# A change to a kernel

A Trainium2 kernel in raw Bass. Each change is traced through the code before it is run; then its result is given, and at the end why.

## The inputs

From the reference program:

~~~python
kernel_name = 'mk_seq_postln_d1_jaxref_r4_5ff5ba'
~~~

The reference program's inputs, by name, type and shape:

~~~text
L0_attn_x: float32 [4, 1024, 512]
L0_attn_wq: float32 [512, 512]
L0_attn_bq: float32 [512]
L0_attn_wk: float32 [512, 512]
L0_attn_bk: float32 [512]
L0_attn_wv: float32 [512, 512]
L0_attn_bv: float32 [512]
L0_attn_wo: float32 [512, 512]
L0_attn_bo: float32 [512]
L0_ffn_gate_w: float32 [8, 512]
L0_ffn_w_gate: float32 [8, 256, 512]
L0_ffn_w_up: float32 [8, 256, 512]
L0_ffn_w_down: float32 [8, 512, 256]
L0_ffn_sh_gate: float32 [512, 512]
L0_ffn_sh_up: float32 [512, 512]
L0_ffn_sh_down: float32 [512, 512]
L0_ffn_se_gate_w: float32 [1, 512]
~~~

## The kernel

This version passes the check below. Parts that the changes do not touch are left out, as marked.

~~~python
from contextlib import ExitStack
import concourse.bass as bass
from concourse import mybir
ALU = mybir.AluOpType
ACT = mybir.ActivationFunctionType
AX = mybir.AxisListType
F32 = mybir.dt.float32
F32R = mybir.dt.float32r
BF16 = mybir.dt.bfloat16
I32 = mybir.dt.int32
U32 = mybir.dt.uint32
P = 128
B, S, D = 4, 1024, 512
# ... lines 14 to 25 left out
BLOCK_PRE = HG * TILES * NHALF
# ... lines 27 to 69 left out
def attention(nc, x, xT, wkqT, wvT, woT, bq, bk, bv, bo, x2, passed):
    inv_rows = nc.dram_tensor("inv_rows", (HG, HALF), F32, kind="Internal").ap()
    with ExitStack() as ctx:
        def sb(name, shape, dt=F32):
            return ctx.enter_context(nc.sbuf_tensor(name, shape, dt))
        def sem(name):
            return ctx.enter_context(nc.semaphore(name))
        ident = sb("ident", [P, P])
# ... lines 78 to 187 left out
        def prologue():
            chunks = [(t, c, None) for t in range(KT) for c in range(C)]
            units = [(0, 0, what) for slot in PLAN for what in slot]
            first = len(chunks) // 4
            yield from chunks[:first]
            done = first
            for i, unit in enumerate(units):
                yield unit
                while done < len(chunks) and (done - first) * len(units) <= i * (len(chunks) - first):
# ... lines 197 to 199 left out
        def _(sp):
# ... lines 201 to 207 left out
            def load_x(b, n, pieces):
                for i in pieces:
# ... lines 210 to 214 left out
                    sp.sem_inc(passed_sp, 1)
                    sp.dma_start(stage[:, i % 2, :],
                                 xT[bass.ds(b, 1), :, c, half * HALF:(half + 1) * HALF].rearrange(
                                     "a p t -> (a p) t")).then_inc(x_in[i % 2], 16)
            def spread(n, par, m=None, between={}):
                sp.wait_ge(proj_free, PROJ * (n + 1))
                sp.sem_inc(passed_sp, 1)
                for h in range(HG):
                    if m is not None:
                        sp.wait_ge(scores_ready, HG * (STEPS * (m + 1) - 1) + h + 1)
                        sp.sem_inc(passed_sp, 1)
# ... lines 226 to 238 left out
            def invert(k, first=False):
# ... lines 240 to 244 left out
                sp.sem_inc(passed_sp, 1)
                if not first:
# ... lines 247 to 249 left out
                sp.sem_inc(passed_sp, 1)
# ... lines 251 to 253 left out
            def body(b, m, g, last):
                if g:
                    invert((b * G + g) * NHALF - 1)
                if g == 0:
                    sp.wait_ge(x2_out[7], 16 * (b + 1))
                    sp.sem_inc(passed_sp, 1)
# ... lines 260 to 277 left out
            def tail(b, last=False):
                sp.wait_ge(sum_done, (b + 1) * SUMS)
                sp.sem_inc(passed_sp, 1)
                first = 2 if last else 0
                sp.dma_start(wo[:, first:C, :], woT[:, first:C, :]).then_inc(wo_in, 16)
                invert((b + 1) * G * NHALF - 1)
                for i in range(KT // 2):
                    sp.dma_start(x_nat[:, 2 * i:2 * i + 2, :],
                                 x[bass.ds(b, 1), 2 * i * P:(2 * i + 2) * P, :].rearrange(
# ... lines 287 to 289 left out
            def store(b, t):
                sp.wait_ge(x2_ready, b * KT + t + 1)
                sp.dma_start(x2[bass.ds(b, 1), t * P:(t + 1) * P, :].rearrange("a p d -> (a p) d"),
                             res_of(t)).then_inc(x2_out[t], 16)
            for t in range(KT):
                sp.sem_inc(x2_out[t], 16)
# ... lines 296 to 322 left out
        def _(pool):
            nc.gpsimd.memset(ident[:], 0.0).then_inc(const_set, 1)
            pool.wait_ge(const_set, 1)
            nc.gpsimd.affine_select(out=ident[:], in_=ident[:], compare_op=ALU.not_equal, fill=1.0, base=0,
# ... lines 327 to 339 left out
            def split_w(n):
                for sel in range(2):
                    pool.wait_ge(w_in[sel], 16 * (n - 1))
                    pool.sem_inc(passed, 1)
                    split(wkq_hi[:, sel], wkq_lo[:, sel], stage[:, sel, :].rearrange("p (c o) -> p c o", c=C),
                          w_high, 2 * n + sel + 1, w_split)
            def split_x(b, chunks):
                for i in chunks:
                    c, half = i % C, i // C
                    pool.wait_ge(x_in[i % 2], 16 * ((b - 1) * (CHUNKS // 2) + i // 2 + 1))
                    pool.sem_inc(passed, 1)
# ... lines 351 to 354 left out
            def normalise(b, g, half):
# ... lines 356 to 358 left out
                nc.gpsimd.tensor_tensor(out, out, rinv, ALU.mult).then_inc(ctx_done, 1)
            def add_bo(b):
                for t in range(KT + 1):
                    if t < KT:
                        pool.wait_ge(xnat_in[t // 2], 16 * (b + 1))
                        nc.gpsimd.tensor_tensor(x_nat[:, t, :], x_nat[:, t, :], bo_bc[:],
                                                ALU.add).then_inc(xbias, 1)
                    if t >= 1:
# ... lines 367 to 371 left out
                        nc.gpsimd.tensor_tensor(shift[:, s, :], minus_mean[:, s, :], rstd[:, s, :],
                                                ALU.mult).then_inc(rstd_made, 1)
# ... lines 374 to 381 left out
            def fold(b, loc):
                i, j = loc // FOLD, loc % FOLD
                for h in range(FOLD_POOL):
# ... lines 385 to 391 left out
                    nc.gpsimd.tensor_tensor(acc[:, h, :], probs[:, (loc - 1) % 2, h, :] if j == 1 else acc[:, h, :],
                                            probs[:, loc % 2, h, :], ALU.add).then_inc(folded, 1)
# ... lines 394 to 413 left out
        def _(pe):
            def three(out, terms, first, last):
                for i, (w, m) in enumerate(terms):
                    done = nc.tensor.matmul(out, w, m, start=first and i == 0, stop=last and i == 2)
# ... lines 418 to 426 left out
            def side_unit(b, m, g, kind, u, place):
# ... lines 428 to 430 left out
                if kind == "proj":
# ... lines 432 to 439 left out
                elif kind == "pre":
# ... lines 441 to 449 left out
                elif kind == "row":
                    pe.wait_ge(side_free, at - SIDE_RING + 1)
                    pe.wait_ge(max_made, NHALF * (m + 1) + u + 1)
                    nc.tensor.transpose(bank[0:HG * TILES, 0:P], max_q[:, u * HG * TILES:(u + 1) * HG * TILES],
                                        ident[:]).then_inc(side_ready, 1)
# ... lines 455 to 500 left out
            def batch(b, last):
                for loc in range(BSTEPS):
                    g = loc // STEPS
                    for slot in range(SLOTS):
# ... lines 505 to 508 left out
                        for kind, u, place in side_in(last, loc, slot):
                            side_unit(b, b * G + g, g, kind, u, place)
# ... lines 511 to 557 left out
        def _(act):
# ... lines 559 to 566 left out
            def side_unit(m, g, kind, u, place):
                if kind == "proj" and u % C == C - 1:
# ... lines 569 to 600 left out
            def batch(b, last):
                for loc in range(BSTEPS):
                    g = loc // STEPS
                    for slot in range(SLOTS):
                        if 1 <= loc < BSTEPS - 1:
                            exps(b, loc + 1, slot)
                        for kind, u, place in side_in(last, loc, slot):
                            side_unit(b * G + g, g, kind, u, place)
# ... lines 609 to 628 left out
            with act.Fori(0, B - 1) as b:
                batch(b, False)
                for t in range(KT):
                    norm(b, t)
                    for loc, h in EXPS_BETWEEN.get(t, ()):
# ... lines 634 to 638 left out
        def _(dve):
            def low(n, u, bank, g):
# ... lines 641 to 645 left out
                nc.vector.scalar_tensor_tensor(out=kq[:, LO[sel], half], in0=bank, scalar=bkq[:, sel, g:g + 1],
                                               in1=kq[:, HI[sel], half].bitcast(F32), op0=ALU.add,
                                               op1=ALU.subtract).then_inc(proj_free, 1)
            def side_unit(m, g, kind, u, place):
                at = base_of(m) + place
                bank = ps_side[:, (base_of(g) + place) % SIDE_RING, :]
                if kind == "low":
                    low(m + 2, u, ps_proj, (g + 2) % G)
                elif kind == "pre":
                    dve.wait_ge(side_ready, at + 1)
                    nc.vector.reduce_max(max_half[:, u // 2, u % 2:u % 2 + 1], bank, AX.X).then_inc(side_free, 1)
                    if u % BLOCK_PRE == BLOCK_PRE - 1:
                        n = HG * TILES
                        part = slice(u // BLOCK_PRE * n, (u // BLOCK_PRE + 1) * n)
                        dve.wait_ge(side_free, at + 1)
                        nc.vector.tensor_reduce(out=max_q[:, part], in_=max_half[:, part], axis=AX.X, op=ALU.max,
                                                negate=True).then_inc(max_made, 1)
                elif kind == "row":
# ... lines 664 to 667 left out
            def invert(k, first=False):
                dve.wait_ge(few_in, 16 * HG * (k + 1))
                if not first:
                    dve.wait_ge(rows_out, 16 * k)
                nc.vector.reciprocal(inv_few[:], sum_few[:]).then_inc(inverted, 1)
            def fold(b, loc):
                i, j = loc // FOLD, loc % FOLD
                for h in range(FOLD_POOL, HG):
# ... lines 676 to 682 left out
                    nc.vector.tensor_tensor(acc[:, h, :], probs[:, (loc - 1) % 2, h, :] if j == 1 else acc[:, h, :],
                                            probs[:, loc % 2, h, :], ALU.add).then_inc(folded_dve, 1)
            def batch(b, last):
                for loc in range(BSTEPS):
                    g = loc // STEPS
                    for slot in range(SLOTS):
                        for kind, u, place in side_in(last, loc, slot):
                            side_unit(b * G + g, g, kind, u, place)
# ... lines 691 to 696 left out
            def v_tile(u, t, bank):
                dve.wait_ge(tail_ready, u + 1)
                nc.vector.tensor_tensor(v_sb[:, t, :], bank, bv_bc[:], ALU.add).then_inc(tail_free, 1)
            def o_tile(u, b, t, bank):
# ... lines 701 to 707 left out
                nc.vector.tensor_tensor(res_of(t), bank, x_nat[:, t, :], ALU.add).then_inc(tail_free, 1)
# ... lines 709 to 714 left out
                nc.vector.tensor_scalar(minus_mean[:, t, :], mv[:, t, 0:1], -1.0, None, ALU.mult)
                nc.vector.tensor_scalar(var_eps[:, t, :], mv[:, t, 1:2], EPS, None, ALU.add).then_inc(var_made, 1)
# ... lines 717 to 750 left out
TT = TOKENS // P
E = 8
H = 256
CH = H // P
NT = 2 * TT + E
SLOTS_ALL = NT * P
# ... lines 757 to 768 left out
def scores(nc, x2, shared, stage, rw, weights_hi_lo, route, sgate_all, ident):
    with ExitStack() as ctx:
        def sb(name, shape, dt=F32):
            return ctx.enter_context(nc.sbuf_tensor(name, shape, dt))
        def sem(name):
            return ctx.enter_context(nc.semaphore(name))
# ... lines 775 to 792 left out
        passed = sem("passed_s")
# ... lines 794 to 797 left out
        def _(sp):
            def load_tile(t, s):
                sp.dma_start(x_t[:, s, :], x2[bass.ds(t * P, P), :]).then_inc(x_in[s], 16)
            sp.wait_ge(rw_zero, 1)
            sp.dma_start(rw_raw[:, :, 0:E + 1], rw).then_inc(rw_in, 16)
# ... lines 803 to 825 left out
        def _(pe):
            def turn(q, s):
# ... lines 828 to 832 left out
                for c in range(C):
                    done = nc.tensor.transpose(ps_t[:, s, c * P:(c + 1) * P], x_t[:, s, c * P:(c + 1) * P], ident[:])
# ... lines 835 to 846 left out
            def back(q, g):
# ... lines 848 to 850 left out
                pe.sem_inc(passed, 1)
                for s in range(4):
                    done = nc.tensor.transpose(ps_b[:, s, :], sT[:, g, s * P:(s + 1) * P], ident[0:RW, 0:RW])
                done.then_inc(back_ready, 1)
            def group(q, g, first, last):
                if first:
# ... lines 857 to 861 left out
                if first:
                    pe.wait_ge(rw_split, 1)
                score(q, g)
                if not first:
# ... lines 866 to 870 left out
        def _(act):
# ... lines 872 to 878 left out
            def group(q, g, first, last):
                if first:
# ... lines 881 to 887 left out
            nc.scalar.activation(th[:], route[:, :, E], ACT.Tanh, scale=0.5).then_inc(th_done, 1)
        @block.vector
        def _(dve):
# ... lines 891 to 894 left out
                    dve.wait_ge(t_hi, 4 * q + s + 1)
                    nc.vector.tensor_tensor(xT_lo[:, g, :, s * P:(s + 1) * P],
                                            ps_t[:, s, :].rearrange("p (c t) -> p c t", c=C),
                                            xT_hi[:, g, :, s * P:(s + 1) * P].bitcast(F32),
                                            ALU.subtract).then_inc(t_lo, 1)
            def take(q, g):
                dve.wait_ge(sc_ready, q + 1)
                if not static(q, 2):
                    dve.wait_ge(back_ready, q - 1)
                nc.vector.tensor_copy(sT[:, g, :], ps_s[0:RW, g, :]).then_inc(sc_taken, 1)
            def read(q):
                dve.wait_ge(back_ready, q + 1)
                nc.vector.tensor_copy(route[:, bass.ds(4 * q, 4), :], ps_b[:, :, 0:E + 1]).then_inc(sc_done, 1)
            def group(q, g, first, last):
                if first:
                    low(q, g)
                if not last:
                    low(q + 1, 1 - g)
                take(q, g)
                if not first:
                    read(q - 1)
                if last:
                    read(q)
            dve.wait_ge(rw_high, 1)
            nc.vector.tensor_tensor(rw_lo[:], rw_raw[:], rw_hi[:].bitcast(F32), ALU.subtract).then_inc(rw_split, 1)
            in_groups(dve, group)
            dve.wait_ge(th_done, 1)
# ... lines 922 to 927 stand in the diff
        made = [(COVER + i - 1, False)] if i else []
        if i < COVER:
            made.append((i, True))
        steps.append(made)
    steps.append([(TT - 1, False)])
    order = [what for step in steps for what in step]
    assert sorted(t for t, _ in order) == list(range(TT))
# ... lines 935 to 941 stand in the diff
        def sem(name):
            return ctx.enter_context(nc.semaphore(name))
        def psum(name, shape):
            return ctx.enter_context(nc.psum_tensor(name, shape, F32))
        x_t = sb("x_t", [P, 4, D])
        xT_hi = sb("xT_hi", [P, 2, C, P], F32R)
        xT_lo = sb("xT_lo", [P, 2, C, P], F32R)
        act_g = sb("act_g", [P, 2, D])
        hid = sb("hid", [P, 2, D])
        hT_hi = sb("hT_hi", [P, 2, C, P], F32R)
        hT_lo = sb("hT_lo", [P, 2, C, P], F32R)
        out_t = sb("out_t", [P, 2, D])
        who_all = sb("who_all", [P, NT], I32)
        x_g = sb("x_g", [P, 4, D])
        e_xT = sb("xT_e", [P, 2, C, P])
        e_act = act_g[:, 0, :].rearrange("p (s h) -> p s h", s=2)
        e_hT = act_g[:, 1, :].rearrange("p (s c t) -> p s c t", s=2, c=CH)
        e_hid = hid[:, 0, :].rearrange("p (s h) -> p s h", s=2)
        y_t = sb("y_t", [P, 4, D])
        expert = sb("expert", [P, TT, E])
        tri = sb("tri", [P, P])
        all_ones = sb("all_ones", [P, P])
        token = sb("token", [P, TT], I32)
        spare = y_t[:].rearrange("p s d -> p (s d)")
        tile_start_i = spare[:, 0:NT * E].rearrange("p (n e) -> p n e", e=E).bitcast(I32)
# ... lines 967 to 974 stand in the diff
        col = [sb(f"col{i}", [P, TT]) for i in range(8)]
        cnt = [sb(f"cnt{i}", [P, E]) for i in range(6)]
# ... lines 977 to 982 stand in the diff
        b_t = gu_sb[:, 4:8, 0, :]
        small = who_all[:].bitcast(F32)
        stats = small[:, 0:24].rearrange("p (s a) -> p s a", s=4)
        mv = small[:, 24:32].rearrange("p (s a) -> p s a", s=4)
        minus_mean, var_eps, rstd, shift_by = [small[:, 32 + 4 * i:36 + 4 * i].rearrange("p (s a) -> p s a", s=4)
                                               for i in range(4)]
        minus_half = sb("minus_half_c", [P, 1])
        ps_t = psum("ps_t", [P, 2, D])
        ps_gu = psum("ps_gu", [P, 2, D])
        ps_hts = psum("ps_hts", [P, 2, D])
# ... lines 993 to 998 stand in the diff
        t_lo = sem("t_lo")
        gu_ready = sem("gu_ready")
        silu_done = sem("silu_done")
        hid_done = sem("hid_done")
        ht_ready = sem("ht_ready")
        ht_hi = sem("ht_hi")
        ht_lo = sem("ht_lo")
        d_ready = sem("d_ready")
# ... lines 1007 to 1023 stand in the diff
        eh_ready = sem("eh_ready")
        esilu_done = sem("esilu_done")
        ehid_done = sem("ehid_done")
        eht_ready = sem("eht_ready")
        eht_done = sem("eht_done")
        ey_ready = sem("ey_ready")
        ey_done = sem("ey_done")
        y_out = [sem(f"y_out{i}") for i in range(4)]
        y_in = [sem(f"y_in{i}") for i in range(4)]
        b_in = [sem(f"b_in{i}") for i in range(4)]
        first_added = sem("first_added")
        added = sem("added")
        stats_made = sem("stats_made")
        aggr_made = sem("c_aggr_made")
        var_made = sem("c_var_made")
        rstd_made = sem("c_rstd_made")
        normal = sem("normal")
        out_done = [sem(f"out_done{i}") for i in range(4)]
        block = ctx.enter_context(nc.Block())
        def turns_of(t, s):
            return 4 * (t - s)
        def expert_pipeline(eng, step):
            step(0, 0)
            for s in range(1, 4):
                step(s, s)
            with eng.Fori(1, NT // 4 - 1) as j:
                for s in range(4):
                    step(4 * j + s, s)
            for s in range(4):
                step(NT - 4 + s, s)
        def is_last(t):
            return isinstance(t, int) and t == NT - 1
        @block.sync
        def _(sp):
            def load_tile(t):
                sp.dma_start(x_t[:, t % 4, :], x2[t * P:(t + 1) * P, :]).then_inc(x_in[t % 4], 16)
            def store_base(t):
                sp.wait_ge(base_done, t + 1)
                sp.dma_start(base[t * P:(t + 1) * P, :], out_t[:, t % 2, :]).then_inc(base_out[t % 2], 16)
            def load_base(t):
                sp.dma_start(b_t[:, t % 4, :], base[t * P:(t + 1) * P, :]).then_inc(b_in[t % 4], 16)
            def store(t):
                q = COMBINE_AT[t]
                sp.wait_ge(normal, q + 1)
# ... lines 1068 to 1084 stand in the diff
                    sp.wait_ge(ey_done, t + 1)
                    sp.dma_start(y[bass.ds(t * P, P), :], y_t[:, s, :]).then_inc(y_out[s], 16)
            for i in range(2):
                sp.wait_ge(base_out[i], 16 * (COVER // 2))
            for t in range(4):
                load_base(t)
            for i in range(TT - COVER):
                t = COVER + i
                if i:
                    for done, _ in COMBINE_STEPS[i - 1]:
                        store(done)
                    if t + 3 < TT:
                        sp.wait_ge(base_done, t)
                        load_tile(t + 3)
                if i + 4 < COVER:
                    sp.wait_ge(first_added, COMBINE_AT[i] + 1)
                    load_base(i + 4)
            for step in COMBINE_STEPS[TT - COVER - 1:]:
                for done, _ in step:
                    store(done)
            for s in range(4):
                sp.wait_ge(out_done[s], 16 * (TT // 4))
        @block.gpsimd
        def _(pool):
            n = [0]
            def after(ins):
                n[0] += 1
                ins.then_inc(made, 1)
                pool.wait_ge(made, n[0])
            after(nc.gpsimd.iota(expert_i, [[0, TT], [1, E]], base=0, channel_multiplier=0))
# ... lines 1115 to 1133 stand in the diff
                    pool.wait_ge(et_ready, t - 3)
                    pool.sem_inc(passed, 1)
                nc.gpsimd.indirect_dma_start(
                    x_g[:, t % 4, :], None, x2, bass.IndirectOffsetOnAxis(ap=who_all[:, t:t + 1].bitcast(U32), axis=0),
                ).then_inc(xg_in[t % 4], 16)
            order = sorted(COMBINE_AT, key=COMBINE_AT.get)
            def gather(q):
                for k in range(2):
                    nc.gpsimd.indirect_dma_start(
                        y_g[:, q % 4, k, :], None, y,
                        bass.IndirectOffsetOnAxis(ap=pos[:, k, order[q]:order[q] + 1].bitcast(U32), axis=0),
                    ).then_inc(y_in[q % 4], 16)
            for s in range(4):
                pool.wait_ge(y_out[s], EXPERT_SLOTS)
            pool.sem_inc(passed, 1)
            for q in range(4):
                gather(q)
            for q in range(TT):
                s = q % 4
                pool.wait_ge(var_made, q + 1)
                nc.gpsimd.tensor_tensor(rstd[:, s, :], var_eps[:, s, :], minus_half[:], ALU.pow).then_inc(rstd_made, 1)
                pool.wait_ge(rstd_made, 2 * q + 1)
                nc.gpsimd.tensor_tensor(shift_by[:, s, :], minus_mean[:, s, :], rstd[:, s, :], ALU.mult).then_inc(rstd_made, 1)
                if q + 4 < TT:
                    gather(q + 4)
        @block.tensor
        def _(pe):
            def turn(t):
# ... lines 1162 to 1165 left out
                if t == COVER:
                    pe.wait_ge(et_done, NT)
                for c in range(C):
                    done = nc.tensor.transpose(ps_t[:, t % 2, c * P:(c + 1) * P],
                                               x_t[:, t % 4, c * P:(c + 1) * P], ident[:])
# ... lines 1171 to 1175 left out
            def up(t):
# ... lines 1177 to 1180 left out
                if t == COVER:
                    pe.wait_ge(ehid_done, NT)
# ... lines 1183 to 1187 left out
            def turn_hidden(t):
# ... lines 1189 to 1192 left out
                if t == COVER:
                    pe.wait_ge(eht_done, NT)
                for c in range(C):
                    done = nc.tensor.transpose(ps_ht[:, c * P:(c + 1) * P], hid[:, t % 2, c * P:(c + 1) * P], ident[:])
                done.then_inc(ht_ready, 1)
            def down(t):
# ... lines 1199 to 1202 left out
                if t == COVER:
                    pe.wait_ge(ey_done, NT)
# ... lines 1205 to 1208 left out
            def expert_turn(t, s):
# ... lines 1210 to 1215 left out
                for c in range(C):
                    done = nc.tensor.transpose(ps_t[:, s % 2, c * P:(c + 1) * P], x_g[:, s, c * P:(c + 1) * P], ident[:])
                done.then_inc(et_ready, 1)
            def expert_up(t, s, e):
                pe.wait_ge(et_done, t + 1)
                if not static(t, 2):
                    pe.wait_ge(ehid_done, t - 1)
                elif t == 0:
                    pe.wait_ge(hid_done, COVER)
                for c in range(C):
                    done = nc.tensor.matmul(ps_gu[:, s % 2, :], e_xT[:, s % 2, c, :],
                                            gu_sb[:, bass.ds(e, 1), c, :].rearrange("p a n -> p (a n)"),
                                            start=c == 0, stop=c == C - 1)
                done.then_inc(eh_ready, 1)
            def expert_turn_hidden(t, s):
                pe.wait_ge(ehid_done, t + 1)
                if not static(t, 2):
                    pe.wait_ge(eht_done, t - 1)
                elif t == 0:
                    pe.wait_ge(ht_hi, COVER)
                    pe.wait_ge(ht_lo, COVER)
                for c in range(CH):
                    done = nc.tensor.transpose(ps_hts[:, s % 2, c * P:(c + 1) * P], e_hid[:, s % 2, c * P:(c + 1) * P], ident[:])
                done.then_inc(eht_ready, 1)
            def expert_down(t, s, e):
                pe.wait_ge(eht_done, t + 1)
                if not static(t, 2):
                    pe.wait_ge(ey_done, t - 1)
                elif t == 0:
                    pe.wait_ge(base_done, COVER)
                for c in range(CH):
                    done = nc.tensor.matmul(ps_d[:, s % 2, :], e_hT[:, s % 2, c, :],
# ... lines 1248 to 1253 stand in the diff
                if first:
                    turn(t)
                up(t)
                if not last:
                    turn(t + 1)
                if not first:
                    down(t - 1)
                turn_hidden(t)
            def expert_step(t, s):
                expert_up(t, s, expert_of(t))
                if not is_last(t):
                    expert_turn(t + 1, (s + 1) % 4)
                if not static(t, 1):
                    expert_down(t - 1, (s - 1) % 4, expert_of(t - 1))
                expert_turn_hidden(t, s)
# ... lines 1269 to 1279 stand in the diff
            pe.wait_ge(expert_known, 1)
            expert_pipeline(pe, expert_step)
            turn(COVER)
            expert_down(NT - 1, 3, expert_of(NT - 1))
            for t in range(COVER, TT):
                up(t)
                if t < TT - 1:
                    turn(t + 1)
                if t > COVER:
                    down(t - 1)
                turn_hidden(t)
            down(TT - 1)
        @block.scalar
        def _(act):
            def x_high(t):
                act.wait_ge(t_ready, t + 1)
                if t >= 2:
                    act.wait_ge(gu_ready, t - 1)
                nc.scalar.activation(xT_hi[:, t % 2], ps_t[:, t % 2, :].rearrange("p (c t) -> p c t", c=C),
                                     ACT.Copy).then_inc(t_hi, 1)
            def gate(t):
                act.wait_ge(gu_ready, t + 1)
                if t >= 2:
                    act.wait_ge(hid_done, t - 1)
                nc.scalar.activation(act_g[:, t % 2, :], ps_gu[:, 0, :], ACT.Silu).then_inc(silu_done, 1)
            def h_high(t):
                act.wait_ge(ht_ready, t + 1)
# ... lines 1307 to 1332 left out
            for t in range(COVER):
# ... lines 1334 to 1337 left out
                if t == 1:
                    act.wait_ge(gap_ready, 1)
                    nc.scalar.activation(col[4][:], col[3][:], ACT.Exp).then_inc(exp_done, 1)
# ... lines 1341 to 1356 left out
        def _(dve):
# ... lines 1358 to 1363 left out
            def hidden(t):
# ... lines 1365 to 1367 left out
                nc.vector.tensor_tensor(hid[:, t % 2, :], act_g[:, t % 2, :], ps_gu[:, 1, :],
                                        ALU.mult).then_inc(hid_done, 1)
# ... lines 1370 to 1375 left out
            def finish(t):
# ... lines 1377 to 1381 left out
                nc.vector.scalar_tensor_tensor(out=out_t[:, t % 2, :], in0=ps_d[:, t % 2, :], scalar=sgate_all[:, t:t + 1],
                                               in1=x_t[:, t % 4, :], op0=ALU.mult, op1=ALU.add).then_inc(base_done, 1)
            def expert_hidden(t, s):
# ... lines 1385 to 1387 left out
                nc.vector.tensor_tensor(e_hid[:, s % 2, :], e_act[:, s % 2, :], ps_gu[:, s % 2, H:2 * H],
                                        ALU.mult).then_inc(ehid_done, 1)
            def expert_h_copy(t, s):
# ... lines 1391 to 1393 left out
                nc.vector.tensor_copy(e_hT[:, s % 2], ps_hts[:, s % 2, 0:H].rearrange("p (c t) -> p c t", c=CH)).then_inc(eht_done, 1)
# ... lines 1395 to 1404 left out
            def combine(t, stored):
# ... lines 1406 to 1412 left out
                nc.vector.scalar_tensor_tensor(out=acc[:, s, :], in0=y_g[:, s, 0, :], scalar=weights[:, 0, t:t + 1],
                                               in1=b_t[:, t % 4, :] if stored else out_t[:, t % 2, :],
                                               op0=ALU.mult, op1=ALU.add).then_inc(first_added, 1)
# ... lines 1416 to 1418 left out
                nc.vector.scalar_tensor_tensor(out=res[:, s, :], in0=y_g[:, s, 1, :], scalar=weights[:, 1, t:t + 1],
                                               in1=acc[:, s, :], op0=ALU.mult, op1=ALU.add).then_inc(added, 1)
# ... lines 1421 to 1425 left out
                nc.vector.tensor_scalar(minus_mean[:, s, :], mv[:, s, 0:1], -1.0, None, ALU.mult)
                nc.vector.tensor_scalar(var_eps[:, s, :], mv[:, s, 1:2], EPS, None, ALU.add).then_inc(var_made, 1)
            n = [0]
            def link(ins):
                n[0] += 1
                ins.then_inc(links, 1)
                dve.wait_ge(links, n[0])
            def over_experts(x):
                return x.unsqueeze(2).broadcast_to((P, TT, E))
            v = nc.vector
            def pick(scores, largest, chosen):
                link(v.tensor_reduce(out=largest[:], in_=scores, axis=AX.X, op=ALU.max))
                link(v.tensor_tensor(big[0], scores, over_experts(largest[:]), ALU.is_equal))
                link(v.scalar_tensor_tensor(out=big[0], in0=big[0], scalar=-float(E), in1=expert[:],
                                            op0=ALU.mult, op1=ALU.add))
                link(v.tensor_reduce(out=col[2][:], in_=big[0], axis=AX.X, op=ALU.min))
                link(v.tensor_scalar(col[2][:], col[2][:], float(E), None, ALU.add))
                link(v.tensor_tensor(chosen, expert[:], over_experts(col[2][:]), ALU.is_equal))
            def first_choice():
                dve.wait_ge(made, 3)
                link(v.tensor_copy(expert[:], expert_i))
                link(v.tensor_copy(tile_start, tile_start_i))
                pick(route[:, :, 0:E], col[0], one[:, 0])
            def second_choice():
                link(v.tensor_scalar(big[1], one[:, 0], -3.0e38, None, ALU.mult))
                link(v.tensor_scalar(big[2], one[:, 0], -3.0e38, 3.0e38, ALU.mult, ALU.add))
                link(v.tensor_tensor(big[1], big[1], big[2], ALU.add))
                link(v.tensor_tensor(big[1], route[:, :, 0:E], big[1], ALU.min))
                pick(big[1], col[1], one[:, 1])
                link(v.tensor_tensor(big[4], one[:, 0], one[:, 1], ALU.add))
                v.tensor_tensor(col[3][:], col[1][:], col[0][:], ALU.subtract).then_inc(gap_ready, 1)
                dve.wait_ge(links, n[0])
                v.tensor_scalar(col[5][:], col[2][:], 0.0, None, ALU.mult).then_inc(visits, 1)
            def count():
                dve.wait_ge(exp_done, 1)
                link(v.tensor_scalar(col[6][:], col[4][:], 1.0, None, ALU.add))
                link(v.reciprocal(weights[:, 0, :], col[6][:]))
                link(v.tensor_tensor(weights[:, 1, :], weights[:, 0, :], col[4][:], ALU.mult))
                dve.wait_ge(counted, 1)
                link(v.tensor_copy(big[0], ps_total.rearrange("p (t e) -> p t e", e=E)))
                src, dst = big[0], big[1]
                first = src
                step = 1
                bufs = [big[1], big[2]]
                while step < TT:
                    dst = bufs[0]
                    bufs.reverse()
                    link(v.tensor_tensor(dst[:, step:, :], src[:, step:, :], src[:, :TT - step, :], ALU.add))
                    link(v.tensor_copy(dst[:, :step, :], src[:, :step, :]))
# ... lines 1475 to 1481 stand in the diff
                link(v.tensor_copy(cnt_i[0][:], cnt[0][:]))
                shift = P.bit_length() - 1
                link(v.tensor_scalar(cnt_i[1][:], cnt_i[0][:], shift, None, ALU.logical_shift_right))
                link(v.tensor_copy(cnt[1][:], cnt_i[1][:]))
                link(v.tensor_scalar(cnt[1][:], cnt[1][:], float(P), None, ALU.mult))
                a, others = cnt[1], [cnt[2], cnt[3]]
                step = 1
                while step < E:
                    b = others[0]
                    others.reverse()
                    link(v.tensor_tensor(b[:, step:], a[:, step:], a[:, :E - step], ALU.add))
                    link(v.tensor_copy(b[:, :step], a[:, :step]))
                    a = b
                    step *= 2
                end = a
                link(v.tensor_tensor(cnt[4][:], end[:], cnt[1][:], ALU.subtract))
                link(v.tensor_tensor(big[3], big[3], cnt[4][:].unsqueeze(1).broadcast_to((P, TT, E)), ALU.add))
                for k in range(2):
                    link(v.tensor_tensor(big[5], big[3], one[:, k], ALU.mult))
                    link(v.tensor_reduce(out=col[7][:], in_=big[5], axis=AX.X, op=ALU.add))
                    link(v.tensor_copy(pos[:, k, :], col[7][:]))
                link(v.tensor_scalar(col_i[0][:], pos[:], P - 1, None, ALU.bitwise_and))
# ... lines 1504 to 1517 stand in the diff
                hidden(t)
                if t < COVER - 1:
                    x_low(t + 1)
                if t:
                    finish(t - 1)
                h_low(t)
                if t == 0:
                    second_choice()
                elif t == 1:
# ... lines 1527 to 1532 stand in the diff
            expert_y_copy(NT - 1, 3)
            for i in range(TT - COVER):
                t = COVER + i
                hidden(t)
                if t < TT - 1:
                    x_low(t + 1)
                if i:
                    finish(t - 1)
                h_low(t)
                for what in COMBINE_STEPS[i]:
                    combine(*what)
            finish(TT - 1)
            for what in COMBINE_STEPS[TT - COVER]:
                combine(*what)
# ... lines 1547 to 1553 stand in the diff
        sgate_all = ctx.enter_context(nc.sbuf_tensor("sgate_all", [P, TT], F32))
        weights = ctx.enter_context(nc.sbuf_tensor("weights", [P, 2, TT], F32))
        pos = ctx.enter_context(nc.sbuf_tensor("pos", [P, 2, TT], I32))
        tile_expert = ctx.enter_context(nc.sbuf_tensor("tile_expert", [P, NT], I32))
        ident_set = ctx.enter_context(nc.semaphore("ident_set"))
        with nc.Block() as block:
            @block.gpsimd
            def _(pool):
                nc.gpsimd.memset(ident[:], 0.0).then_inc(ident_set, 1)
                pool.wait_ge(ident_set, 1)
                nc.gpsimd.affine_select(out=ident[:], in_=ident[:], compare_op=ALU.not_equal, fill=1.0, base=0,
                                        pattern=[[-1, P]], channel_multiplier=1).then_inc(ident_set, 1)
                pool.wait_ge(ident_set, 2)
        gu_sb = ctx.enter_context(nc.sbuf_tensor("gu_sb", [P, E, C, 2 * H], F32))
        wd_sb = ctx.enter_context(nc.sbuf_tensor("wd_sb", [P, E, CH, D], F32))
        sgu_hi, sgu_lo = [ctx.enter_context(nc.sbuf_tensor(f"sgu_{i}", [P, C, 2, D], F32R)) for i in ("hi", "lo")]
        sd_hi, sd_lo = [ctx.enter_context(nc.sbuf_tensor(f"sd_{i}", [P, C, D], F32R)) for i in ("hi", "lo")]
        def weights_hi_lo(k, c):
            return (sd_hi[:, c, :], sd_lo[:, c, :]) if k == 2 else (sgu_hi[:, c, k, :], sgu_lo[:, c, k, :])
# ... lines 1573 to 1579 stand in the diff
        attention(nc, x, xT, wkqT, wvT, woT, bq, bk, bv, bo, x2.rearrange("(b s) d -> b s d", b=B), passed)
        moe(nc, x2, shg, shu, shd, rw, wgu, wd, out, passed)
def kernel(L0_attn_x, L0_attn_wq, L0_attn_bq, L0_attn_wk, L0_attn_bk, L0_attn_wv, L0_attn_bv, L0_attn_wo,
           L0_attn_bo, L0_ffn_gate_w, L0_ffn_w_gate, L0_ffn_w_up, L0_ffn_w_down, L0_ffn_sh_gate, L0_ffn_sh_up,
           L0_ffn_sh_down, L0_ffn_se_gate_w):
    import numpy as np
    import concourse.bacc as bacc
    from concourse.bass_utils import run_bass_kernel_spmd
    def array(a):
        return np.ascontiguousarray(np.asarray(a))
    def turned(w):
        w = np.asarray(w)
        return array(w.T.reshape(-1, P, w.shape[0]).transpose(1, 0, 2))
    x = array(L0_attn_x)
    kq = np.stack([turned(L0_attn_wk), turned(L0_attn_wq)])
    arrays = {
        "x": x,
        "xT": array(x.transpose(0, 2, 1).reshape(B, C, P, S).transpose(0, 2, 1, 3)),
        "wkqT": array(kq.reshape(2, P, C, G, P).transpose(3, 1, 0, 2, 4)),
        "wvT": turned(L0_attn_wv),
        "woT": turned(L0_attn_wo),
        "bq": array(np.asarray(L0_attn_bq).reshape(G, P).T),
        "bk": array(np.asarray(L0_attn_bk).reshape(G, P).T),
        "bv": array(L0_attn_bv),
        "bo": array(L0_attn_bo),
        "shg": turned(L0_ffn_sh_gate),
        "shu": turned(L0_ffn_sh_up),
        "shd": turned(L0_ffn_sh_down),
# ... lines 1608 to 1613 left out
    drams = {n: nc.dram_tensor(n, a.shape, F32, kind="ExternalInput").ap() for n, a in arrays.items()}
    out = nc.dram_tensor("out", (TOKENS, D), F32, kind="ExternalOutput").ap()
# ... lines 1616 to 1618 left out
~~~

## The check

Each version is built for the chip and then run in the instruction-level simulator with its race detector on. The run must end, and the outputs must be finite and agree with the reference within bounds. A version can fail by a data race, a semaphore race, a deadlock, NaN or inf, wrong values, a read of memory that it has not written, or a refusal by the build. The simulator fills memory that was never written with NaN and refuses most reads of bytes that still belong to an earlier tile.

## Change 1, to the kernel above

~~~diff
--- before.py
+++ after.py
@@ -922,6 +922,12 @@
             nc.vector.tensor_scalar(sgate_all[:], th[:], 0.5, 0.5, ALU.mult, ALU.add).then_inc(gate_done, 1)
 COVER = 12
 EXPERT_SLOTS = 16 * (NT // 4)
+TABLE_PARTS = 8
+PART = 2 * TT // TABLE_PARTS
+COUNT_COLUMNS_AFTER = 3
+TABLE_AFTER = {3: (0, 1), 4: (2, 3), 5: (4, 5), 6: (6, 7)}
+LOOK_UP_AFTER = {4: (0, 1), 5: (2, 3), 6: (4, 5), 7: (6, 7)}
+WHO_AFTER = 7
 def combine_plan():
     steps = []
     for i in range(TT - COVER):
@@ -935,7 +941,7 @@
     return steps, {t: q for q, (t, _) in enumerate(order)}
 COMBINE_STEPS, COMBINE_AT = combine_plan()
 def feed_forward(nc, x2, sgu_hi, sgu_lo, sd_hi, sd_lo, wgu, wd, base, y, gu_sb, wd_sb, route, sgate_all, weights, pos,
-                 tile_expert, table, ident, out, passed):
+                 tile_expert, ident, out, passed):
     with ExitStack() as ctx:
         def sb(name, shape, dt=F32):
             return ctx.enter_context(nc.sbuf_tensor(name, shape, dt))
@@ -967,8 +973,7 @@
         tile_start = spare[:, NT * E:2 * NT * E].rearrange("p (n e) -> p n e", e=E)
         ends = spare[:, 2 * NT * E:3 * NT * E].rearrange("p (n e) -> p n e", e=E)
         expert_i = spare[:, 3 * NT * E:3 * NT * E + TT * E].rearrange("p (t e) -> p t e", e=E).bitcast(I32)
-        rows = spare[:, 2 * NT * E:2 * NT * E + 4 * TT].rearrange("p (a k t) -> p a k t", a=2, k=2)
-        zero_table = sb("zero_table", [P, NT], I32)
+        rows = spare[:, 3 * NT * E:3 * NT * E + 4 * TT].rearrange("p (a k t) -> p a k t", a=2, k=2)
         spare_too = x_g[:].rearrange("p s (t e) -> p (s t) e", e=E)
         big = [spare_too[:, i * TT:(i + 1) * TT, :] for i in range(6)]
         one = spare_too[:, 6 * TT:8 * TT, :].rearrange("p (k t) e -> p k t e", k=2)
@@ -977,6 +982,9 @@
         cnt_i = [sb(f"cnt_i{i}", [P, E], I32) for i in range(3)]
         col_i = [sb(f"col_i{i}", [P, 2, TT], I32) for i in range(5)]
         te = spare[:, 0:NT]
+        columns = spare[:, 3 * NT * E + 4 * TT:3 * NT * E + 4 * TT + P]
+        in_tile = x_g[:].rearrange("p s d -> p (s d)").rearrange("p (i c m) -> p i c m", i=2, c=PART)
+        of_tile = spare[:, NT * E:NT * E + 2 * PART * NT].rearrange("p (i c n) -> p i c n", i=2, c=PART)
         y_g = gu_sb[:, 0:4, 0:2, :]
         acc = gu_sb[:, 0:4, 2, :]
         res = gu_sb[:, 0:4, 3, :]
@@ -993,6 +1001,7 @@
         ps_d = psum("ps_d", [P, 2, D])
         ps_ht = ps_hts[:, 0, :]
         ps_rank, ps_total = ps_hts[:, 1, 0:TT * E], ps_hts[:, 1, TT * E:2 * TT * E]
+        ps_who, ps_count = ps_hts[:, 1, 0:NT], ps_hts[:, 1, P:2 * P]
         x_in = [sem(f"xt_in{i}") for i in range(4)]
         t_ready = sem("t_ready")
         t_hi = sem("t_hi")
@@ -1007,17 +1016,18 @@
         base_done = sem("base_done")
         base_out = [sem("base_out0"), sem("base_out1")]
         made = sem("made")
-        zeroed = sem("zeroed")
         links = sem("links")
         visits = sem("visits")
         counted = sem("counted")
         gap_ready = sem("gap_ready")
         exp_done = sem("exp_done")
-        placed = sem("placed")
         expert_known = sem("expert_known")
-        scattered = sem("scattered")
+        ranked = sem("ranked")
+        columns_made = sem("columns_made")
+        part_made = sem("part_made")
+        part_read = sem("part_read")
         gu_in = sem("gu_in")
-        who_in = sem("who_in")
+        who_known = sem("who_known")
         xg_in = [sem(f"xg_in{i}") for i in range(4)]
         et_ready = sem("et_ready")
         et_done = sem("et_done")
@@ -1068,17 +1078,12 @@
                 sp.dma_start(out[t * P:(t + 1) * P, :], res[:, q % 4, :]).then_inc(out_done[q % 4], 16)
             for t in range(4):
                 load_tile(t)
-            sp.wait_ge(made, 5)
-            sp.dma_start(table.rearrange("(p n) a -> p (n a)", p=P), zero_table[:]).then_inc(zeroed, 16)
             for e in range(E):
                 sp.dma_start(gu_sb[:, e], wgu[e]).then_inc(gu_in, 16)
                 sp.dma_start(wd_sb[:, e], wd[e]).then_inc(gu_in, 16)
             for t in range(COVER):
                 store_base(t)
                 load_tile(t + 4)
-                if t == COVER - 3:
-                    sp.wait_ge(scattered, 16 * 2 * TT)
-                    sp.dma_start(who_all[:], table.rearrange("(p n) a -> p (n a)", p=P)).then_inc(who_in, 16)
             with sp.Fori(0, NT // 4) as j:
                 for s in range(4):
                     t = 4 * j + s
@@ -1115,19 +1120,10 @@
             after(nc.gpsimd.iota(token[:], [[P, TT]], base=0, channel_multiplier=1))
             after(nc.gpsimd.iota(tile_start_i, [[P, NT], [0, E]], base=0, channel_multiplier=0))
             after(nc.gpsimd.memset(all_ones[:], 1.0))
-            after(nc.gpsimd.memset(zero_table[:], 0))
             after(nc.gpsimd.affine_select(out=tri[:], in_=all_ones[:], compare_op=ALU.is_gt, fill=0.0, base=0,
                                           pattern=[[1, P]], channel_multiplier=-1))
             after(nc.gpsimd.memset(minus_half[:], -0.5))
-            pool.wait_ge(placed, 1)
-            pool.wait_ge(zeroed, 16)
-            pool.sem_inc(passed, 1)
-            for t in range(TT):
-                for v in range(2):
-                    nc.gpsimd.indirect_dma_start(
-                        table, bass.IndirectOffsetOnAxis(ap=col_i[4][:, v, t:t + 1].bitcast(U32), axis=0),
-                        token[:, t:t + 1], None).then_inc(scattered, 16)
-            pool.wait_ge(who_in, 16)
+            pool.wait_ge(who_known, 1)
             pool.sem_inc(passed, 1)
             for t in range(NT):
                 if t >= 4:
@@ -1248,6 +1244,12 @@
                                             wd_sb[:, bass.ds(e, 1), c, :].rearrange("p a n -> p (a n)"),
                                             start=c == 0, stop=c == CH - 1)
                 done.then_inc(ey_ready, 1)
+            def look_up(part):
+                pe.wait_ge(part_made, part + 1)
+                for c in range(PART):
+                    done = nc.tensor.matmul(ps_who, in_tile[:, part % 2, c, :], of_tile[:, part % 2, c, :],
+                                            start=part == 0 and c == 0, stop=part == TABLE_PARTS - 1 and c == PART - 1)
+                done.then_inc(part_read, 1)
             def expert_of(t):
                 return pe.value_load(tile_expert[0:1, bass.ds(t, 1)], min_val=0, max_val=E - 1)
             def step(t, first, last):
@@ -1269,11 +1271,16 @@
             for t in range(COVER):
                 step(t, t == 0, t == COVER - 1)
                 if t == 1:
-                    pe.wait_ge(made, 6)
+                    pe.wait_ge(made, 5)
                     pe.wait_ge(visits, 1)
                     flat = big[4].rearrange("p t e -> p (t e)")
                     nc.tensor.matmul(ps_rank, tri[:], flat, start=True, stop=True)
                     nc.tensor.matmul(ps_total, all_ones[:], flat, start=True, stop=True).then_inc(counted, 1)
+                if t == COUNT_COLUMNS_AFTER:
+                    pe.wait_ge(ranked, 1)
+                    nc.tensor.matmul(ps_count, all_ones[:], tri[:], start=True, stop=True).then_inc(columns_made, 1)
+                for part in LOOK_UP_AFTER.get(t, ()):
+                    look_up(part)
             expert_turn(0, 0)
             down(COVER - 1)
             pe.wait_ge(gu_in, 16 * 2 * E)
@@ -1475,7 +1482,8 @@
                     src = dst
                     step *= 2
                 link(v.tensor_tensor(big[3], src[:], first[:], ALU.subtract))
-                link(v.tensor_tensor(big[3], big[3], ps_rank.rearrange("p (t e) -> p t e", e=E), ALU.add))
+                v.tensor_tensor(big[3], big[3], ps_rank.rearrange("p (t e) -> p t e", e=E), ALU.add).then_inc(ranked, 1)
+                dve.wait_ge(ranked, 1)
                 return src
             def positions(src):
                 link(v.tensor_scalar(cnt[0][:], src[:, TT - 1, :], float(P - 1), None, ALU.add))
@@ -1504,14 +1512,29 @@
                 link(v.tensor_scalar(col_i[1][:], pos[:], shift, None, ALU.logical_shift_right))
                 link(v.tensor_copy(rows[:, 0], col_i[0][:]))
                 link(v.tensor_copy(rows[:, 1], col_i[1][:]))
-                link(v.scalar_tensor_tensor(out=rows[:, 0], in0=rows[:, 0], scalar=float(NT), in1=rows[:, 1],
-                                            op0=ALU.mult, op1=ALU.add))
-                v.tensor_copy(col_i[4][:], rows[:, 0]).then_inc(placed, 1)
-                dve.wait_ge(placed, 1)
+                link(v.tensor_copy(col[0][:], token[:]))
                 link(v.tensor_tensor(ends, tile_start, end[:].unsqueeze(1).broadcast_to((P, NT, E)), ALU.is_ge))
                 link(v.tensor_reduce(out=te, in_=ends, axis=AX.X, op=ALU.add))
                 link(v.tensor_scalar(te, te, float(E - 1), None, ALU.min))
                 v.tensor_copy(tile_expert[:], te).then_inc(expert_known, 1)
+                dve.wait_ge(expert_known, 1)
+            def table_part(part):
+                k, first = part * PART // TT, part * PART % TT
+                if part == 0:
+                    dve.wait_ge(columns_made, 1)
+                    link(v.tensor_copy(columns, ps_count))
+                if part >= 2:
+                    dve.wait_ge(part_read, part - 1)
+                v.tensor_tensor(in_tile[:, part % 2], rows[:, 0, k, first:first + PART].unsqueeze(2).broadcast_to((P, PART, P)),
+                                columns.unsqueeze(1).broadcast_to((P, PART, P)), ALU.is_equal)
+                for c in range(PART):
+                    t = first + c
+                    done = v.tensor_scalar(of_tile[:, part % 2, c, :], columns[:, 0:NT], rows[:, 1, k, t:t + 1],
+                                           col[0][:, t:t + 1], ALU.is_equal, ALU.mult)
+                done.then_inc(part_made, 1)
+            def who():
+                dve.wait_ge(part_read, TABLE_PARTS)
+                v.tensor_copy(who_all[:], ps_who).then_inc(who_known, 1)
             x_low(0)
             first_choice()
             for t in range(COVER):
@@ -1527,6 +1550,10 @@
                     running = count()
                 elif t == 2:
                     positions(running)
+                for part in TABLE_AFTER.get(t, ()):
+                    table_part(part)
+                if t == WHO_AFTER:
+                    who()
             finish(COVER - 1)
             expert_pipeline(dve, expert_step)
             x_low(COVER)
@@ -1547,7 +1574,6 @@
 def moe(nc, x2, shg, shu, shd, rw, wgu, wd, out, passed):
     base = nc.dram_tensor("base", (TOKENS, D), F32, kind="Internal").ap()
     y = nc.dram_tensor("y_slots", (SLOTS_ALL, D), F32, kind="Internal").ap()
-    table = nc.dram_tensor("table", (SLOTS_ALL, 1), I32, kind="Internal").ap()
     with ExitStack() as ctx:
         ident = ctx.enter_context(nc.sbuf_tensor("ident_m", [P, P], F32))
         route = ctx.enter_context(nc.sbuf_tensor("route", [P, TT, E + 1], F32))
@@ -1573,7 +1599,7 @@
         stage = wd_sb[:].rearrange("p e c d -> p (e c) d")[:, 0:3 * C, :].rearrange("p (k c) d -> p k c d", k=3)
         scores(nc, x2, (shg, shu, shd), stage, rw, weights_hi_lo, route, sgate_all, ident)
         feed_forward(nc, x2, sgu_hi, sgu_lo, sd_hi, sd_lo, wgu, wd, base, y, gu_sb, wd_sb, route, sgate_all, weights,
-                     pos, tile_expert, table, ident, out, passed)
+                     pos, tile_expert, ident, out, passed)
 def build(nc, x, xT, wkqT, wvT, woT, bq, bk, bv, bo, shg, shu, shd, rw, wgu, wd, out):
     x2 = nc.dram_tensor("x2", (TOKENS, D), F32, kind="Internal").ap()
     with nc.semaphore("passed") as passed:
~~~

### Trace

1. Hunks in order.
- Constants: `TABLE_PARTS = 8`, `PART = 2*TT/8`, schedules `TABLE_AFTER`, `LOOK_UP_AFTER`, `WHO_AFTER = 7`.
- `table` leaves the signature, `moe` and the call.
- `rows` moves to offset `3*NT*E` of `spare`; `zero_table` goes.
- New views: `columns` and `of_tile` in `spare` (`y_t`), `in_tile` in `x_g`.
- `ps_who`, `ps_count` in `ps_hts[:, 1]`, the bank of `ps_rank`/`ps_total`.
- Semaphores `zeroed`, `placed`, `scattered`, `who_in` out; `ranked`, `columns_made`, `part_made`, `part_read`, `who_known` in.
- SP loses the table zeroing and the `who_all` load; Pool loses a memset and the scatter, and waits `who_known`.
- PE: `look_up`, `made` 6 to 5, the `ps_count` matmul.
- DVE: `ranked`, copy of `token` into `col[0]`, `table_part`, `who`.

2. Numbers. With TOKENS = 4·1024 (the line is left out), TT = 32, NT = 72, PART = 8, `spare` has 2048 columns.
- `tile_start` 576..1152, `ends` 1152..1728, `te` 0..72, `expert_i` 1728..1984.
- `rows` 1728..1856, `columns` 1856..1984, `of_tile` 576..576+1152 = 1728. All in bounds; `of_tile`, `rows` and `columns` are disjoint.
- `in_tile` is 2·8·128 = 2048 columns, all of `x_g`; slot 0 covers `big[0..3]`, slot 1 covers `big[4]`, `big[5]` and `one`.
- `ps_who` is columns 0..72, `ps_count` 128..256, both over `ps_rank` (0..256).
SBUF shrinks by `zero_table`; semaphores grow by one.

3. `made`. Pool order is now `expert_i` 1, `token` 2, `tile_start_i` 3, `all_ones` 4, `tri` 5, `minus_half` 6. PE needs `tri`, so 5 is right. DVE's `wait_ge(made, 3)` covers `token` for the new copy into `col[0]`. Is `minus_half` still ordered? `after` makes Pool wait for 6 itself before the `pow`.

4. Do the new views overwrite live data?
- `rows` and `columns` over `expert_i`: last read by `link(v.tensor_copy(expert[:], expert_i))`, linked at the start.
- `of_tile` over `tile_start` and `ends`: both readers are linked in `positions` at t = 2; the writes start at t = 3.
- `in_tile` over `big` and `one`: the DVE readers in `positions` are linked; `end` lives in `cnt`. PE's read of `big[4]` ended at `counted`, which `count` waits on.
- `col[0]`: last read by the subtract signalling `gap_ready`; ACT waits on it, raises `exp_done`, and `count` waits on that.
- `y_t` is next written in the expert pipeline, after `who` has waited `part_read` 8; `x_g` is gathered only after `who_known`.
Each alias is dead at its first new write.

5. The PSUM bank, DVE side against PE. `ps_count` is written after `pe.wait_ge(ranked, 1)`; `ranked` rides on the last read of `ps_rank`, and the `ps_total` copy was linked earlier. `table_part(0)` waits `columns_made` and links the copy of `ps_count`. Can `look_up(0)` write the bank during that copy? It waits `part_made` 1, raised later on DVE than the link. `who` reads after `part_read` 8. The bank is next written by `expert_turn_hidden(1)` into `ps_hts[:, 1, 0:256]`, after `ehid_done` 2, raised by a DVE instruction that depends on the gather and so on `who_known`. `ps_ht` is `ps_hts[:, 0, :]`, a separate 2 KiB bank.

6. Accumulation across trips. The Trainium skill, "PSUM — Partial Sum Buffer", states that a first matmul clears written-bits over its whole bank on the quadrants it writes, and that two groups open at once in one bank and quadrant cannot both begin with such a matmul. The `ps_who` group opens at t = 4 (part 0, c 0) and stops at t = 7 (part 7, c 7). `ps_count` started at t = 3, before it. Between, PE writes `ps_t`, `ps_gu`, `ps_d` and `ps_ht`, none in this bank; the bodies of `up` and `down` are partly left out. One group is open.

7. Part counters by hand. DVE makes parts 0,1 at t = 3 and 2,3 at t = 4; PE reads 0,1 after `step(4)`.
- Part 2 (slot 0) waits `part_read` 1, the end of `look_up(0)`; part 3 waits 2; part 7 waits 6, the end of part 5 in slot 1.
- `look_up(p)` waits `part_made` p+1. Totals are 8 and 8.
Can a wait be met by different increments? Each semaphore has one producer engine and counts in its order. `part_read` sits on the last matmul; the same page states matmuls complete in program order.

8. Deadlock? PE after `step(3)` waits `ranked`, raised at t = 1 on DVE. DVE after `h_low(3)` waits `columns_made`, which PE raises right after `turn_hidden(3)`. At t = 4, PE `step(4)` needs `hidden(4)` and `finish` of earlier tiles, all issued on DVE ahead of `table_part(2)`; then `look_up(0)` needs only t = 3 work. At t = 6, DVE part 6 waits `part_read` 5, part 4 looked up after `step(6)`. At t = 7, `who` waits 8, given by look-ups 6,7 after `step(7)`, whose `hidden(7)` precedes `who`. The chain runs forward at every trip.

9. Same-engine neighbours in `table_part`. The reads of `columns`, `rows` and `col[0]` follow links. The `is_equal` into `in_tile` carries no increment; only the eighth `tensor_scalar` raises `part_made`. Is PE's read of `in_tile` ordered? The PSUM page states that VectorE's queue is a strict FIFO and that an increment on an engine instruction fires at completion; the warned hazard concerns a following instruction on the same engine reading fresh data, and none of the nine reads another's output. The unchanged pair writing `minus_mean` without an increment and `var_eps` with `var_made` shows the detector extending the increment to the earlier write. The removed `wait_ge(placed, 1)` guarded `rows` against `ends`, which no longer overlap.

10. Values. `tri[p, j]` is 1 where j − p > 0, so `all_ones.T @ tri` gives `columns[q, j] = j`. `in_tile[p, c, m] = (pos & 127 == m)`; `of_tile[p, c, n] = (n == pos >> 7) · token`, with n up to 71. The sum gives `who[m, n]`, the token in slot n·128+m, and 0 for empty slots, as the zeroed table at row m·NT+n did. Parts 0–3 take k = 0, `first` 0, 8, 16, 24; parts 4–7 take k = 1. Each cell has at most one nonzero term, at most 4095. Are such integers exact through a float32 matmul? The operands are F32, the dtype of the expert matmuls; the Trainium skill does not say how many bits the array keeps.

11. Legality. Output 72 and 128 columns fit a bank. Both pointer scalars are F32. Each DVE instruction has at most one PSUM input; `who` writes I32 to SBUF. Removed SP waits (`made` 5, `scattered`) guarded only `zero_table`, `table` and `who_all`; the `gu_sb` loads touch nothing that Pool's instructions counted by `made` write.

12. Weighing. No fault follows from the printed lines. The riskiest accesses are the rewrite of `in_tile` and `of_tile` slots, closed by `dve.wait_ge(part_read, part - 1)`, and the reuse of the rank bank, closed by `pe.wait_ge(ranked, 1)`. The remaining doubt is the un-incremented `in_tile` write and lines left out. The forecast is a pass.

Verdict before the run: it passes the check (chance of passing: 77 in 100).

### Result

The version passed the check. It also gave the right result on a Trainium2 chip.

## Why change 1 passed

A near version failed with a data race:

~~~text
PsumBankConflict: PSUM bank conflict (core 0): DVE READ(ps_hts) and the earlier PE WRITE(ps_hts) both use PSUM bank 5, partitions 0-31, and nothing orders them: the earlier instruction is PE instruction #5383 and engine DVE is only synchronized with PE instructions through #5375.
Prior Instruction I-15364 :  PE Matmult out=[dt.float32@ps_hts_set+512:[[1024, 128], [1, 72]]] in=[dt.float32@y_t_set+1656:[[2048, 128], [1, 72]], dt.float32@x_g_set+1920:[[2048, 128], [1, 128]]] start_tensor_calc=False stop_tensor_calc=False tile_size=(128, 128) tile_position=(0, 0)  update:S[part_read]++1
[cut]
~~~

From that version to this one:

~~~diff
--- before.py
+++ after.py
@@ -983,4 +983,5 @@
         col_i = [sb(f"col_i{i}", [P, 2, TT], I32) for i in range(5)]
         te = spare[:, 0:NT]
+        columns = spare[:, 3 * NT * E + 4 * TT:3 * NT * E + 4 * TT + P]
         in_tile = x_g[:].rearrange("p s d -> p (s d)").rearrange("p (i c m) -> p i c m", i=2, c=PART)
         of_tile = spare[:, NT * E:NT * E + 2 * PART * NT].rearrange("p (i c n) -> p i c n", i=2, c=PART)
@@ -1520,12 +1521,14 @@
             def table_part(part):
                 k, first = part * PART // TT, part * PART % TT
-                dve.wait_ge(columns_made, 1)
+                if part == 0:
+                    dve.wait_ge(columns_made, 1)
+                    link(v.tensor_copy(columns, ps_count))
                 if part >= 2:
                     dve.wait_ge(part_read, part - 1)
                 v.tensor_tensor(in_tile[:, part % 2], rows[:, 0, k, first:first + PART].unsqueeze(2).broadcast_to((P, PART, P)),
-                                ps_count.unsqueeze(1).broadcast_to((P, PART, P)), ALU.is_equal)
+                                columns.unsqueeze(1).broadcast_to((P, PART, P)), ALU.is_equal)
                 for c in range(PART):
                     t = first + c
-                    done = v.tensor_scalar(of_tile[:, part % 2, c, :], ps_count[:, 0:NT], rows[:, 1, k, t:t + 1],
+                    done = v.tensor_scalar(of_tile[:, part % 2, c, :], columns[:, 0:NT], rows[:, 1, k, t:t + 1],
                                            col[0][:, t:t + 1], ALU.is_equal, ALU.mult)
                 done.then_inc(part_made, 1)
~~~

The weakest place is the bank `ps_hts[:, 1]`, which now holds `ps_rank`, `ps_total`, `ps_count` and `ps_who`. The rule comes from the Trainium skill, "PSUM — Partial Sum Buffer": two engines on one bank and quadrant collide even at disjoint columns, so the guard goes by bank. `ps_who` (columns 0 to 72) and `ps_count` (128 to 256) are disjoint yet share the bank.

This version reads `ps_count` once, in `link(v.tensor_copy(columns, ps_count))` at part 0, before `part_made` reaches 1, so every `look_up` follows it. Later parts read `columns` in SBUF.

The near version read `ps_count` in every `table_part`. Its message names a PE matmul writing 72 columns at `ps_hts_set+512` and raising `part_read`, the last of a `look_up`. The operand `x_g_set+1920` is 1024 + 7·128 and `y_t_set+1656` is 576 + 576 + 7·72: slot 1, c = 7. VectorE is synchronized through #5375, eight instructions before #5383, one `look_up` of `PART` = 8 matmuls. The printed text does not name the reader; it is likely `table_part(2)`, whose `dve.wait_ge(part_read, part - 1)` covers `look_up(0)` but not `look_up(1)`. That wait stands here too and suffices, because it guards only the SBUF slot being rewritten.

The trace in hindsight. Step 5 decided it: it asked whether `look_up(0)` could write the bank during the copy of `ps_count` and closed it with the link ahead of `part_made` 1, the line the near version lacked. Step 2 inferred TT = 32 from a left-out line; the offsets 1920 and 1656 in the message agree with `PART` = 8 and NT = 72. Step 6 rested on the left-out bodies of `up` and `down`. Step 9 leaned on an unchanged pair for the `in_tile` write without an increment; the detector accepted it. Step 10's doubt over exact token numbers through a float32 matmul is settled for these inputs by the right result on the chip.

To carry over. When a change places a second PSUM view in a bank that matmuls keep writing over several trips, list every VectorE or ScalarE read of that bank and check that each is ordered against all those matmuls, since disjoint columns give no protection. A wait that frees an SBUF slot two parts back does not cover the matmuls of the part in between.
